# Re-slotting the FFN work (hidden activations, both GEMMs, final combine) and the ACT evacuation copies in the raw-Bass cross-attention plus two-expert FFN pipeline

A Trainium2 kernel in raw Bass, reviewed for correctness before it was run.

## The reference

~~~python
import numpy as np
import jax
import jax.numpy as jnp
def _softmax(x, axis=-1):
    return jax.nn.softmax(x, axis=axis)
def _gelu(x):
    return jax.nn.gelu(x, approximate=True)
def _silu(x):
    return jax.nn.silu(x)
def _sigmoid(x):
    return jax.nn.sigmoid(x)
def _layernorm(x, axis=-1, eps=1e-05):
    m = jnp.mean(x, axis=axis, keepdims=True)
    v = jnp.var(x, axis=axis, keepdims=True)
    return (x - m) / jnp.sqrt(v + eps)
def _scatter_add(tgt, idx, src, axis=0):
    return tgt.at[idx].add(src)
def _segment_sum(src, seg, n):
    return jax.ops.segment_sum(src, seg, n)
kernel_name = 'mk_xattn_ffn_d1_seqx_r8_6cfca1'
def setup_inputs(seed: int=0):
    np.random.seed(seed)
    _w = jnp.asarray
    def _rec_inputs():
        import jax
        import jax.numpy as jnp
        _rk = jax.random.key(seed)
        x = 7.22e-05 + 1 * jax.random.normal(jax.random.fold_in(_rk, 1), (16, 128, 256), jnp.float32)
        _lenS = 128 - jax.random.randint(jax.random.fold_in(_rk, 7), (16,), 0, max(1, 128 // 4) + 1, jnp.int32)
        _lenS2 = 128 - jax.random.randint(jax.random.fold_in(_rk, 8), (16,), 0, max(1, 128 // 4) + 1, jnp.int32)
        _ctx_2048P = jax.random.normal(jax.random.fold_in(_rk, 11), (16, 16, 256), jnp.float32)
        _ctx_2048c = jax.random.dirichlet(jax.random.fold_in(_rk, 511), 0.3 * jnp.ones((16,), jnp.float32), (16, 128))
        _ctx_2048t = jnp.einsum('bsk,bkd->bsd', _ctx_2048c, _ctx_2048P)
        _ctx_2048t = _ctx_2048t * jax.lax.rsqrt(jnp.mean(jnp.square(_ctx_2048t)) + 1e-12) * 0.953939
        ctx_2048 = 4.13588e-05 + 0.999923 * (_ctx_2048t + 0.3 * jax.random.normal(jax.random.fold_in(_rk, 611), (16, 128, 256), jnp.float32))
        return (x, ctx_2048)
    x, ctx_2048 = _rec_inputs()
    def _L0_xattn_setup():
        import jax, jax.numpy as jnp
        import numpy as np
        N_HEAD = 8
        key = jax.random.key(seed)
        k1, k2, k3 = jax.random.split(key, 3)
        B, D, L = (4, 128, 256)
        q = jax.random.normal(k1, (B, D, L), dtype=jnp.float32)
        k = jax.random.normal(k2, (B, D, L), dtype=jnp.float32)
        v = jax.random.normal(k3, (B, D, L), dtype=jnp.float32)
        gamma = jnp.ones((), dtype=jnp.float32)
        return {'q': q, 'k': k, 'v': v, 'gamma': gamma}
    _L0_xattn_all = _L0_xattn_setup()
    _L0_xattn_in = {k: v for k, v in _L0_xattn_all.items() if k in ('gamma',)}
    del _L0_xattn_all
    def _L0_ffn_setup():
        import jax, jax.numpy as jnp
        import numpy as np
        H = 256
        key = jax.random.key(seed)
        ks = jax.random.split(key, 10)
        s = 1.0 / np.sqrt(H)
        x = jax.random.normal(ks[0], (4, 256, H), dtype=jnp.float32)
        Wg = jax.random.uniform(ks[1], (2, H), jnp.float32, -s, s)
        W0a = jax.random.uniform(ks[2], (2 * H, H), jnp.float32, -s, s)
        b0a = jax.random.uniform(ks[3], (2 * H,), jnp.float32, -s, s)
        W0b = jax.random.uniform(ks[4], (H, 2 * H), jnp.float32, -s, s)
        b0b = jax.random.uniform(ks[5], (H,), jnp.float32, -s, s)
        W1a = jax.random.uniform(ks[6], (2 * H, H), jnp.float32, -s, s)
        b1a = jax.random.uniform(ks[7], (2 * H,), jnp.float32, -s, s)
        W1b = jax.random.uniform(ks[8], (H, 2 * H), jnp.float32, -s, s)
        b1b = jax.random.uniform(ks[9], (H,), jnp.float32, -s, s)
        return {'x': x, 'Wg': Wg, 'W0a': W0a, 'b0a': b0a, 'W0b': W0b, 'b0b': b0b, 'W1a': W1a, 'b1a': b1a, 'W1b': W1b, 'b1b': b1b}
    _L0_ffn_all = _L0_ffn_setup()
    _L0_ffn_in = {k: v for k, v in _L0_ffn_all.items() if k in ('Wg', 'W0a', 'b0a', 'W0b', 'b0b', 'W1a', 'b1a', 'W1b', 'b1b')}
    del _L0_ffn_all
    return {'x': x, 'ctx_2048': ctx_2048, 'L0_xattn_gamma': _L0_xattn_in['gamma'], 'L0_ffn_Wg': _L0_ffn_in['Wg'], 'L0_ffn_W0a': _L0_ffn_in['W0a'], 'L0_ffn_b0a': _L0_ffn_in['b0a'], 'L0_ffn_W0b': _L0_ffn_in['W0b'], 'L0_ffn_b0b': _L0_ffn_in['b0b'], 'L0_ffn_W1a': _L0_ffn_in['W1a'], 'L0_ffn_b1a': _L0_ffn_in['b1a'], 'L0_ffn_W1b': _L0_ffn_in['W1b'], 'L0_ffn_b1b': _L0_ffn_in['b1b']}
def reference(x, ctx_2048, L0_xattn_gamma, L0_ffn_Wg, L0_ffn_W0a, L0_ffn_b0a, L0_ffn_W0b, L0_ffn_b0b, L0_ffn_W1a, L0_ffn_b1a, L0_ffn_W1b, L0_ffn_b1b):
    import jax
    import jax.numpy as jnp
    def _L0_xattn_ref(q, k, v, gamma):
        import jax, jax.numpy as jnp
        import numpy as np
        N_HEAD = 8
        B, Dq, Lq = q.shape
        Dv, Lk = (v.shape[-2], v.shape[-1])
        h = N_HEAD
        dq = Dq // h
        dv = Dv // h
        qh = q.reshape(B, h, dq, Lq)
        kh = k.reshape(B, h, dq, Lk)
        vh = v.reshape(B, h, dv, Lk)
        scale = 1.0 / jnp.sqrt(jnp.asarray(dq, dtype=q.dtype))
        qk = jnp.einsum('bhdq,bhdl->bhql', qh, kh) * scale
        sm = jax.nn.softmax(qk, axis=-1)
        ret = jnp.einsum('bhql,bhdl->bhdq', sm, vh)
        ret = ret.reshape(B, Dv, Lq)
        return gamma * ret
    def _L0_ffn_ref(x, Wg, W0a, b0a, W0b, b0b, W1a, b1a, W1b, b1b):
        import jax, jax.numpy as jnp
        import numpy as np
        H = 256
        scores = jax.nn.softmax(jnp.einsum('bsh,eh->bse', x, Wg), axis=-1)
        top_expert = jnp.argmax(scores, axis=-1)
        h0 = jax.nn.gelu(jnp.einsum('bsh,fh->bsf', x, W0a) + b0a, approximate=False)
        out0 = jnp.einsum('bsf,hf->bsh', h0, W0b) + b0b
        h1 = jax.nn.relu(jnp.einsum('bsh,fh->bsf', x, W1a) + b1a)
        out1 = jnp.einsum('bsf,hf->bsh', h1, W1b) + b1b
        mask0 = (top_expert == 0).astype(x.dtype)[..., None]
        return out0 * mask0 + out1 * (1.0 - mask0)
    x = x + _L0_xattn_ref(_layernorm(x, axis=-1), ctx_2048, ctx_2048, L0_xattn_gamma)
    x = x + _L0_ffn_ref(_layernorm(x, axis=-1), L0_ffn_Wg, L0_ffn_W0a, L0_ffn_b0a, L0_ffn_W0b, L0_ffn_b0b, L0_ffn_W1a, L0_ffn_b1a, L0_ffn_W1b, L0_ffn_b1b)
    return x
_drawn_inputs = setup_inputs
def setup_inputs(seed=0):
    import zlib
    import numpy as np
    out = dict(_drawn_inputs(seed))
    spreads = {}
    factors = {'L0_ffn_b0a': 6.217, 'L0_ffn_b0b': 2.916, 'L0_ffn_b1a': 5.067, 'L0_ffn_b1b': 2.784}
    for name, (base, spread) in spreads.items():
        noise = np.random.default_rng([zlib.crc32(name.encode()), seed]).standard_normal(out[name].shape)
        drawn = base * np.exp(spread * noise) if base else spread * noise
        out[name] = jnp.asarray(drawn.astype(out[name].dtype))
    for name, factor in factors.items():
        out[name] = (out[name] * factor).astype(out[name].dtype)
    return out
~~~

## The kernel before

This version passed the check below.

~~~python
from contextlib import ExitStack
import concourse.bass as bass
from concourse import mybir
F32 = mybir.dt.float32
F32R = mybir.dt.float32r
BF16 = mybir.dt.bfloat16
ACT = mybir.ActivationFunctionType
ALU = mybir.AluOpType
AX = mybir.AxisListType
B, C, L = 16, 128, 256
HEADS = 8
DH = C // HEADS
LC = L // 128
EXPERTS = 2
HID = 2 * L
HM = HID // 128
UNITS = EXPERTS * HM
EPS = 1e-5
SCALE = float(DH) ** -0.5
PAIRS = HEADS // 2
SLOTS = B * PAIRS
Q_PART = (1, 1, 0)
K_PART = (2, 3, 2)
STACK = DH * len(Q_PART)
ROWS = STACK + 2
STACK_INC = 2 * len(Q_PART) * 16
LEAD = 7
AHEAD = 4
EARLY = {2: -5, 3: -2}
QK = 3
XV = 4
X1 = 8
def build(nc, qkin, xvin, w1, w2, b1, b2, wg, gamma, out):
    with ExitStack() as stack:
        def sb(name, shape, dt=F32):
            return stack.enter_context(nc.sbuf_tensor(name, shape, dt))
        def pb(name, shape, dt=F32):
            return stack.enter_context(nc.psum_tensor(name, shape, dt))
        def sem(name):
            return stack.enter_context(nc.semaphore(name))
        qk = sb("qk", [128, QK, 2, L])
        parts = sb("parts", [128, 2, 4, L], F32R)
        qkst = sb("qkst", [128, 4, PAIRS, 2, L], F32R)
        xv = sb("xv", [128, XV, 2, L])
        vt = sb("vt", [128, 2, LC * HEADS, 32])
        w1t = sb("w1t", [128, LC, EXPERTS, HID])
        w2t = sb("w2t", [128, UNITS, L])
        b1t = sb("b1t", [128, UNITS])
        wgb = sb("wgb", [128, EXPERTS, L])
        wgd = sb("wgd", [128, L])
        gam = sb("gam", [128, 1])
        identf = sb("identf", [128, 128])
        onesb = sb("onesb", [128, 128], BF16)
        power = sb("power", [128, 1])
        bias_f = sb("bias_f", [128, EXPERTS * L])
        bias_r = sb("bias_r", [128, EXPERTS * L])
        bias_p = sb("bias_p", [128, 3, EXPERTS * L], BF16)
        bias_rows = sb("bias_rows", [128, EXPERTS * L], BF16)
        mv1 = sb("mv1", [128, 2, 16])
        mv2 = sb("mv2", [128, 2, 16])
        nmax = sb("nmax", [128, 2, LC, 2, PAIRS])
        mhigh = sb("mhigh", [HEADS, 2, L], F32R)
        mlow = sb("mlow", [HEADS, 2, L], F32R)
        P = sb("P", [128, 2, PAIRS, 2, LC, L])
        ods = sb("ods", [128, 2, L])
        rden = sb("rden", [128, LC * HEADS])
        attT = sb("attT", [128, LC, C])
        x1 = sb("x1", [128, X1, L])
        xn = sb("xn", [128, 2, L])
        gate_prod = sb("gate_prod", [128, L])
        lead = sb("lead", [128, X1])
        mask = sb("mask", [128, X1, EXPERTS])
        xnT = sb("xnT", [128, 2, LC, 2 * C])
        hid = sb("hid", [128, UNITS, 2 * C])
        yt = sb("yt", [128, 2, L])
        y = sb("y", [128, 2, L])
        smax = pb("smax", [128, 2, LC, L])
        st = pb("st", [128, 2, LC, L])
        od = pb("od", [128, 2 * L])
        ff = [pb(f"ff{n}", [128, 2, 2 * C]) for n in range(2)]
        tr = pb("tr", [128, 2, LC, 128])
        s_qk = [sem(f"s_qk{n}") for n in range(QK)]
        s_xv = [sem(f"s_xv{n}") for n in range(XV)]
        s_w1, s_w2, s_small = sem("s_w1"), sem("s_w2"), sem("s_small")
        s_stk = [sem(f"s_stk{n}") for n in range(4)]
        s_mst = [sem(f"s_mst{n}") for n in range(4)]
        s_st = [sem(f"s_st{n}") for n in range(2)]
        s_const, s_ones, s_kones, s_kones_p, s_bias, s_wgd, s_vones = map(
            sem, ("s_const", "s_ones", "s_kones", "s_kones_p", "s_bias", "s_wgd", "s_vones"))
        s_stat1, s_aggr1, s_var1, s_rstd1, s_qn = map(sem, ("s_stat1", "s_aggr1", "s_var1", "s_rstd1", "s_qn"))
        s_hi, s_lo, s_k0hi, s_k0lo = map(sem, ("s_hi", "s_lo", "s_k0hi", "s_k0lo"))
        s_smax, s_max, s_mT, s_mhi, s_mrow = map(sem, ("s_smax", "s_max", "s_mT", "s_mhi", "s_mrow"))
        s_sc, s_exp, s_vt, s_pv = map(sem, ("s_sc", "s_exp", "s_vt", "s_pv"))
        s_ods, s_odT, s_rden, s_attT, s_aT, s_x1 = map(
            sem, ("s_ods", "s_odT", "s_rden", "s_attT", "s_aT", "s_x1"))
        s_stat2, s_aggr2, s_var2, s_rstd2, s_xn = map(sem, ("s_stat2", "s_aggr2", "s_var2", "s_rstd2", "s_xn"))
        s_lead, s_mask = sem("s_lead"), sem("s_mask")
        s_xT, s_xTc = sem("s_xT"), sem("s_xTc")
        s_g1, s_hid, s_g2 = sem("s_g1"), sem("s_hid"), sem("s_g2")
        s_y0, s_y = sem("s_y0"), sem("s_y")
        block = stack.enter_context(nc.Block())
        def prepared(n):
            return [c for c in range(2, B) if EARLY.get(c, PAIRS * (c - AHEAD) + 2) == n]
        def stack_copy(eng, c, e, r):
            qp, kp = Q_PART[r], K_PART[r]
            eng.dma_start(qkst[64 * e + DH * r:64 * e + DH * (r + 1), c % 4, :, :, :].bitcast(F32),
                          parts[64 * e:64 * e + 64, c % 2, qp:kp + 1:kp - qp, :].bitcast(F32)
                          ).then_inc(s_stk[c % 4], 16)
        @block.sync
        def _(sp):
            def load_qk(c):
                if c >= QK:
                    sp.wait_ge(s_lo, c - QK + 1)
                sp.dma_start(qk[:, c % QK, :, :].rearrange("p n l -> p (n l)"), qkin[c]).then_inc(s_qk[c % QK], 16)
            def load_xv(c):
                if c >= XV:
                    sp.wait_ge(s_x1, c - XV + 1)
                sp.dma_start(xv[:, c % XV, :, :].rearrange("p n l -> p (n l)"), xvin[c]).then_inc(s_xv[c % XV], 16)
            def stacks(c):
                if c >= 4:
                    sp.wait_ge(s_sc, PAIRS * (c - 3))
                for r in range(3):
                    sp.wait_ge((s_hi, s_lo, s_lo)[r], c + 1)
                    for e in range(2):
                        stack_copy(sp, c, e, r)
            def max_rows(c):
                for n, part in enumerate((mhigh, mlow)):
                    sp.wait_ge((s_mhi, s_mrow)[n], c + 1)
                    sp.dma_start(qkst[STACK + n:STACK + n + 65:64, c % 4, :, 0, :].bitcast(F32),
                                 part[:, c % 2, :].bitcast(F32)).then_inc(s_mst[c % 4], 16)
            def store(b):
                sp.wait_ge(s_y, b + 1)
                sp.dma_start(out[b], y[:, b % 2, :]).then_inc(s_st[b % 2], 16)
            load_qk(0)
            load_qk(1)
            sp.wait_ge(s_kones, 1)
            sp.wait_ge(s_kones_p, 1)
            sp.wait_ge(s_hi, 1)
            sp.wait_ge(s_k0hi, 1)
            stack_copy(sp, 0, 0, 0)
            sp.wait_ge(s_k0lo, 1)
            stack_copy(sp, 0, 0, 1)
            sp.wait_ge(s_lo, 1)
            stack_copy(sp, 0, 0, 2)
            load_qk(2)
            stacks(1)
            sp.dma_start(wgb[:, :, :].rearrange("p a c -> p (a c)"), wg.partition_broadcast(128)).then_inc(s_small, 16)
            sp.dma_start(bias_f[:, :], b2.partition_broadcast(128)).then_inc(s_small, 16)
            sp.dma_start(gam[:, :], gamma.partition_broadcast(128)).then_inc(s_small, 16)
            sp.dma_start(b1t[:, :], b1).then_inc(s_small, 16)
            max_rows(0)
            load_xv(0)
            load_qk(3)
            stacks(2)
            load_xv(1)
            load_qk(4)
            sp.dma_start(w1t[:, :, :, :].rearrange("p a e f -> p (a e f)"), w1).then_inc(s_w1, 16)
            sp.dma_start(w2t[:, :, :].rearrange("p u l -> p (u l)"), w2).then_inc(s_w2, 16)
            load_xv(2)
            max_rows(1)
            stacks(3)
            load_qk(5)
            for b in range(B):
                if 1 <= b and b + 1 < B:
                    max_rows(b + 1)
                if b + 3 < B:
                    load_xv(b + 3)
                if b + 4 < B:
                    stacks(b + 4)
                if b + 6 < B:
                    load_qk(b + 6)
                if b >= 5:
                    store(b - 5)
            for b in range(B - 5, B):
                store(b)
            for n in range(2):
                sp.wait_ge(s_st[n], 16 * (B // 2))
        @block.gpsimd
        def _(pool):
            def rstd(b, mv, s_var, s_rstd):
                pool.wait_ge(s_var, b + 1)
                pool.tensor_tensor(mv[:, b % 2, 11:12], mv[:, b % 2, 10:11], power[:, :], ALU.pow).then_inc(s_rstd, 1)
            def low(c):
                pool.wait_ge(s_hi, c + 1)
                pool.tensor_tensor(parts[:, c % 2, 0:4:3, :], qk[:, c % QK, :, :], parts[:, c % 2, 1:3, :],
                                   ALU.subtract).then_inc(s_lo, 1)
            def pad_values(b):
                pool.wait_ge(s_xv[b % XV], 16 * (b // XV + 1))
                if b >= 2:
                    pool.wait_ge(s_pv, b - 1)
                pool.tensor_copy(vt[:, b % 2, :, 0:DH], xv[:, b % XV, 1, :].rearrange("p (h d) -> p h d", d=DH)).then_inc(s_vt, 1)
            def masks(b):
                pool.wait_ge(s_lead, b + 1)
                for e, op in enumerate((ALU.is_ge, ALU.is_lt)):
                    pool.tensor_scalar(mask[:, b % X1, e:e + 1], lead[:, b % X1:b % X1 + 1], 0.0, None,
                                       op).then_inc(s_mask, 1)
            pool.memset(power[:, :], -0.5).then_inc(s_const, 1)
            pool.wait_ge(s_const, 1)
            pool.memset(qkst[96:128, :, :, 1, :].rearrange("p s j l -> p (s j) l").bitcast(F32), 1.0).then_inc(s_kones_p, 1)
            pool.wait_ge(s_kones_p, 1)
            pool.wait_ge(s_k0hi, 1)
            pool.tensor_tensor(parts[:, 0, 3, :], qk[:, 0, 1, :], parts[:, 0, 2, :], ALU.subtract).then_inc(s_k0lo, 1)
            rstd(0, mv1, s_var1, s_rstd1)
            rstd(1, mv1, s_var1, s_rstd1)
            pool.memset(identf[:, :], 0.0).then_inc(s_const, 1)
            pool.wait_ge(s_const, 2)
            pool.affine_select(out=identf[:, :], in_=identf[:, :], compare_op=ALU.not_equal, fill=1.0,
                               base=0, pattern=[[-1, 128]], channel_multiplier=1).then_inc(s_const, 1)
            low(1)
            pool.memset(vt[:, :, :, DH:].rearrange("p s h d -> p (s h) d"), 0.0).then_inc(s_vones, 1)
            pool.wait_ge(s_vones, 1)
            pool.memset(vt[:, :, :, DH:DH + 1].rearrange("p s h d -> p (s h) d"), 1.0).then_inc(s_vones, 1)
            pool.wait_ge(s_vones, 2)
            for n in range(-LEAD, SLOTS):
                b, j = divmod(n, PAIRS)
                for c in prepared(n):
                    rstd(c, mv1, s_var1, s_rstd1)
                    low(c)
                if n == -1:
                    pad_values(0)
                if b < 0:
                    continue
                if j == 2 and b + 1 < B:
                    pad_values(b + 1)
                if j == 0 and b >= 2:
                    rstd(b - 2, mv2, s_var2, s_rstd2)
                if j == 2 and b >= 2:
                    masks(b - 2)
            rstd(B - 2, mv2, s_var2, s_rstd2)
            masks(B - 2)
            rstd(B - 1, mv2, s_var2, s_rstd2)
            masks(B - 1)
        @block.vector
        def _(dve):
            def moments(b, src, mv, s_stat, s_aggr, s_var):
                m = mv[:, b % 2, :]
                dve.bn_stats(m[:, 0:6], src).then_inc(s_stat, 1)
                dve.wait_ge(s_stat, b + 1)
                dve.bn_aggr(m[:, 8:10], m[:, 0:6]).then_inc(s_aggr, 1)
                dve.wait_ge(s_aggr, b + 1)
                dve.tensor_scalar_add(m[:, 10:11], m[:, 9:10], EPS).then_inc(s_var, 1)
            def moments1(c):
                dve.wait_ge(s_qk[c % QK], 16 * (c // QK + 1))
                moments(c, qk[:, c % QK, 0, :], mv1, s_stat1, s_aggr1, s_var1)
            def q_norm(c):
                m = mv1[:, c % 2, :]
                dve.wait_ge(s_rstd1, c + 1)
                dve.tensor_scalar(qk[:, c % QK, 0, :], qk[:, c % QK, 0, :], m[:, 8:9], m[:, 11:12],
                                  ALU.subtract, ALU.mult).then_inc(s_qn, 1)
            def take_max(c, j):
                dve.wait_ge(s_smax, PAIRS * c + j + 1)
                if j == 0 and c >= 2:
                    dve.wait_ge(s_mT, c - 1)
                dve.tensor_reduce(nmax[:, c % 2, :, :, j].rearrange("p a e -> p e a"), smax[:, :, :, :], AX.X, ALU.max,
                                  negate=True).then_inc(s_max, 1)
            def max_parts(c):
                dve.wait_ge(s_mhi, c + 1)
                if c >= 2:
                    dve.wait_ge(s_mst[(c - 2) % 4], 32 * ((c - 2) // 4 + 1))
                dve.tensor_tensor(mlow[:, c % 2, :], tr[0:HEADS, 1, :, :].rearrange("p a t -> p (a t)"),
                                  mhigh[:, c % 2, :], ALU.subtract).then_inc(s_mrow, 1)
            def normalise(b):
                dve.wait_ge(s_odT, b + 1)
                by_head = od[:, :].rearrange("p (n d) -> p n d", d=32)
                dve.reciprocal(rden[:, :], by_head[:, :, DH]).then_inc(s_rden, 1)
                dve.wait_ge(s_rden, b + 1)
                dve.tensor_tensor(attT[:, :, :].rearrange("p a (h d) -> p (a h) d", d=DH), by_head[:, :, 0:DH],
                                  rden[:, :].unsqueeze(2).to_broadcast([128, LC * HEADS, DH]),
                                  ALU.mult).then_inc(s_attT, 1)
            def residual(b):
                dve.wait_ge(s_aT, b + 1)
                if b == 0:
                    dve.wait_ge(s_small, 64)
                dve.wait_ge(s_xv[b % XV], 16 * (b // XV + 1))
                if b >= X1:
                    dve.wait_ge(s_y, b - X1 + 1)
                dve.scalar_tensor_tensor(out=x1[:, b % X1, :], in0=od[:, 0:L], scalar=gam[:, 0:1], in1=xv[:, b % XV, 0, :],
                                         op0=ALU.mult, op1=ALU.add).then_inc(s_x1, 1)
            def moments2(b):
                dve.wait_ge(s_x1, b + 1)
                moments(b, x1[:, b % X1, :], mv2, s_stat2, s_aggr2, s_var2)
            def x_norm(b):
                m = mv2[:, b % 2, :]
                dve.wait_ge(s_rstd2, b + 1)
                if b >= 2:
                    dve.wait_ge(s_xT, b - 1)
                dve.tensor_scalar(xn[:, b % 2, :], x1[:, b % X1, :], m[:, 8:9], m[:, 11:12],
                                  ALU.subtract, ALU.mult).then_inc(s_xn, 1)
            def gate(b):
                dve.wait_ge(s_xn, b + 1)
                if b == 0:
                    dve.wait_ge(s_wgd, 1)
                dve.tensor_tensor_reduce(out=gate_prod[:, :], in0=xn[:, b % 2, :], in1=wgd[:, :], scale=1.0,
                                         scalar=0.0, op0=ALU.mult, op1=ALU.add,
                                         accum_out=lead[:, b % X1:b % X1 + 1]).then_inc(s_lead, 1)
            def final(b):
                t = b % 2
                dve.wait_ge(s_g2, b + 1)
                dve.wait_ge(s_mask, 2 * (b + 1))
                dve.scalar_tensor_tensor(out=yt[:, t, :], in0=ff[t][:, 0, :], scalar=mask[:, b % X1, 0:1],
                                         in1=x1[:, b % X1, :], op0=ALU.mult, op1=ALU.add).then_inc(s_y0, 1)
                dve.wait_ge(s_y0, b + 1)
                if b >= 2:
                    dve.wait_ge(s_st[t], 16 * (b // 2))
                dve.scalar_tensor_tensor(out=y[:, t, :], in0=ff[t][:, 1, :], scalar=mask[:, b % X1, 1:2],
                                         in1=yt[:, t, :], op0=ALU.mult, op1=ALU.add).then_inc(s_y, 1)
            def gate_and_bias():
                dve.memset(onesb[:, :], 1.0).then_inc(s_ones, 1)
                dve.memset(bias_rows[:, :], 0.0).then_inc(s_ones, 1)
                dve.wait_ge(s_small, 64)
                dve.tensor_tensor(wgd[:, :], wgb[:, 0, :], wgb[:, 1, :], ALU.subtract).then_inc(s_wgd, 1)
                dve.tensor_copy(bias_p[:, 0, :], bias_f[:, :]).then_inc(s_bias, 1)
                dve.wait_ge(s_bias, 1)
                dve.tensor_tensor(bias_r[:, :], bias_f[:, :], bias_p[:, 0, :], ALU.subtract).then_inc(s_bias, 1)
                dve.wait_ge(s_bias, 2)
                dve.tensor_copy(bias_p[:, 1, :], bias_r[:, :]).then_inc(s_bias, 1)
                dve.wait_ge(s_bias, 3)
                dve.tensor_tensor(bias_p[:, 2, :], bias_r[:, :], bias_p[:, 1, :], ALU.subtract).then_inc(s_bias, 1)
                dve.wait_ge(s_bias, 4)
                dve.wait_ge(s_ones, 2)
                for n in range(3):
                    dve.tensor_copy(bias_rows[32 * n:32 * n + 1, :], bias_p[32 * n:32 * n + 1, n, :]).then_inc(s_bias, 1)
            dve.memset(qkst[32:64, :, :, 1, :].rearrange("p s j l -> p (s j) l").bitcast(F32), 1.0).then_inc(s_kones, 1)
            moments1(0)
            q_norm(0)
            dve.wait_ge(s_qn, 1)
            dve.tensor_copy(parts[:, 0, 1, :], qk[:, 0, 0, :]).then_inc(s_hi, 1)
            dve.wait_ge(s_hi, 1)
            dve.tensor_tensor(parts[:, 0, 0, :], qk[:, 0, 0, :], parts[:, 0, 1, :], ALU.subtract).then_inc(s_lo, 1)
            moments1(1)
            q_norm(1)
            for n in range(-LEAD, SLOTS):
                b, j = divmod(n, PAIRS)
                c, k = divmod(n + LEAD, PAIRS)
                if c < B:
                    take_max(c, k)
                for p in prepared(n):
                    moments1(p)
                for p in prepared(n - 1):
                    q_norm(p)
                if k == 0 and 1 <= c <= B:
                    max_parts(c - 1)
                if n == -1:
                    gate_and_bias()
                if j == 0 and b >= 2:
                    residual(b - 2)
                    moments2(b - 2)
                    if b >= 6 and b % 2 == 0:
                        final(b - 5)
                if j == 1 and b >= 2:
                    x_norm(b - 2)
                    gate(b - 2)
                if j == 3 and b >= 1:
                    normalise(b - 1)
                    if b >= 5 and b % 2:
                        final(b - 5)
            residual(B - 2)
            moments2(B - 2)
            final(B - 5)
            x_norm(B - 2)
            gate(B - 2)
            normalise(B - 1)
            residual(B - 1)
            moments2(B - 1)
            x_norm(B - 1)
            gate(B - 1)
            for b in range(B - 4, B):
                final(b)
        @block.scalar
        def _(act):
            def high(c):
                act.wait_ge(s_qn, c + 1)
                if c >= 2:
                    act.wait_ge(s_stk[(c - 2) % 4], STACK_INC * ((c - 2) // 4 + 1))
                act.activation(parts[:, c % 2, 1:3, :], qk[:, c % QK, :, :], ACT.Copy).then_inc(s_hi, 1)
            def exp(b, j):
                if j == 0 and b >= 2:
                    act.wait_ge(s_pv, b - 1)
                act.wait_ge(s_sc, PAIRS * b + j + 1)
                act.activation(P[:, b % 2, j, :, :, :].rearrange("p e a l -> p (e a l)"),
                               st[:, :, :, :].rearrange("p e a l -> p (e a l)"), ACT.Exp,
                               scale=SCALE).then_inc(s_exp, 1)
            def copy_max(c):
                if c >= 2:
                    act.wait_ge(s_mst[(c - 2) % 4], 32 * ((c - 2) // 4 + 1))
                act.wait_ge(s_mT, c + 1)
                act.activation(mhigh[:, c % 2, :], tr[0:HEADS, 1, :, :].rearrange("p a t -> p (a t)"),
                               ACT.Copy).then_inc(s_mhi, 1)
            def copy_od(b):
                act.wait_ge(s_pv, b + 1)
                act.activation(ods[:, :, :].rearrange("p g l -> p (g l)"), od[:, :], ACT.Copy).then_inc(s_ods, 1)
            def copy_xT(b):
                act.wait_ge(s_xT, b + 1)
                act.activation(xnT[:, b // 2 % 2, :, b % 2 * C:(b % 2 + 1) * C], tr[:, 0, :, :],
                               ACT.Copy).then_inc(s_xTc, 1)
            def hidden(i, u):
                if u % 2 == 0:
                    act.wait_ge(s_g1, UNITS // 2 * i + u // 2 + 1)
                if u == 0 and i:
                    act.wait_ge(s_g2, 2 * i)
                act.activation(hid[:, u, :], ff[u // 2 % 2][:, u % 2, :],
                               ACT.Gelu if u < HM else ACT.Relu, bias=b1t[:, u:u + 1]).then_inc(s_hid, 1)
            act.wait_ge(s_qk[0], 16)
            act.activation(parts[:, 0, 2, :], qk[:, 0, 1, :], ACT.Copy).then_inc(s_k0hi, 1)
            act.wait_ge(s_kones, 1)
            act.wait_ge(s_kones_p, 1)
            act.wait_ge(s_hi, 1)
            act.wait_ge(s_k0hi, 1)
            stack_copy(act, 0, 1, 0)
            act.wait_ge(s_k0lo, 1)
            stack_copy(act, 0, 1, 1)
            act.wait_ge(s_lo, 1)
            stack_copy(act, 0, 1, 2)
            high(1)
            for n in range(-LEAD, SLOTS):
                b, j = divmod(n, PAIRS)
                c, k = divmod(n + LEAD, PAIRS)
                if b >= 0:
                    exp(b, j)
                if k == 0 and 1 <= c <= B:
                    copy_max(c - 1)
                for p in prepared(n - 2):
                    high(p)
                if j == 0 and b >= 5 and b % 2:
                    for u in range(6, 8):
                        hidden((b - 5) // 2, u)
                if j == 1 and b >= 1:
                    if b >= 4 and b % 2 == 0:
                        if b == 4:
                            act.wait_ge(s_small, 64)
                        for u in range(4):
                            hidden((b - 4) // 2, u)
                    copy_od(b - 1)
                if j == 3 and b >= 2:
                    copy_xT(b - 2)
                    if b >= 4 and b % 2 == 0:
                        for u in range(4, 6):
                            hidden((b - 4) // 2, u)
            for u in range(4):
                hidden(B // 2 - 2, u)
            copy_od(B - 1)
            copy_xT(B - 2)
            for u in range(4, 8):
                hidden(B // 2 - 2, u)
            copy_xT(B - 1)
            for u in range(UNITS):
                hidden(B // 2 - 1, u)
        @block.tensor
        def _(pe):
            def maxima(c, j):
                s = c % 4
                if j == 0:
                    pe.wait_ge(s_stk[s], STACK_INC * (c // 4 + 1))
                if c or j:
                    pe.wait_ge(s_max, PAIRS * c + j)
                for a in range(LC):
                    for e in range(2):
                        rows = slice(64 * e, 64 * e + STACK)
                        mm = pe.matmul(smax[:, e, a, :], qkst[rows, s, j, 0, a * 128:(a + 1) * 128],
                                       qkst[rows, s, j, 1, :], start=True, stop=True)
                mm.then_inc(s_smax, 1)
            def scores(b, j):
                s = b % 4
                if j == 0:
                    pe.wait_ge(s_mst[s], 32 * (b // 4 + 1))
                if b or j:
                    pe.wait_ge(s_exp, PAIRS * b + j)
                for a in range(LC):
                    for e in range(2):
                        rows = slice(64 * e, 64 * e + ROWS)
                        mm = pe.matmul(st[:, e, a, :], qkst[rows, s, j, 1, a * 128:(a + 1) * 128],
                                       qkst[rows, s, j, 0, :], start=True, stop=True)
                mm.then_inc(s_sc, 1)
            def values(b):
                pe.wait_ge(s_exp, PAIRS * (b + 1))
                pe.wait_ge(s_vt, b + 1)
                if b:
                    pe.wait_ge(s_x1, b)
                for e in range(2):
                    for a in range(LC):
                        for j in range(PAIRS):
                            mm = pe.matmul(od[32 * j:32 * j + 32, e * L:(e + 1) * L], vt[:, b % 2, HEADS * a + PAIRS * e + j, :],
                                           P[:, b % 2, j, e, a, :], start=a == 0, stop=a == LC - 1)
                mm.then_inc(s_pv, 1)
            def transpose_od(b):
                pe.wait_ge(s_ods, b + 1)
                for a in range(LC):
                    for e in range(2):
                        mm = pe.transpose(od[:, (2 * a + e) * 128:(2 * a + e + 1) * 128],
                                          ods[:, e, a * 128:(a + 1) * 128], identf[:, :])
                mm.then_inc(s_odT, 1)
            def transpose_att(b):
                pe.wait_ge(s_attT, b + 1)
                for a in range(LC):
                    mm = pe.transpose(od[:, a * 128:(a + 1) * 128], attT[:, a, :], identf[:, :])
                mm.then_inc(s_aT, 1)
            def transpose_max(c, after):
                pe.wait_ge(s_max, PAIRS * (c + 1))
                if after:
                    pe.wait_ge(s_xTc, after)
                if c:
                    pe.wait_ge(s_mrow, c)
                for a in range(LC):
                    mm = pe.transpose(tr[0:HEADS, 1, a, :], nmax[:, c % 2, a, :, :].rearrange("p e j -> p (e j)"),
                                      identf[:, :])
                mm.then_inc(s_mT, 1)
            def transpose_x(b, after):
                pe.wait_ge(s_xn, b + 1)
                if b:
                    pe.wait_ge(s_xTc, b)
                pe.wait_ge(s_mrow, after)
                for a in range(LC):
                    mm = pe.transpose(tr[:, 0, a, :], xn[:, b % 2, a * 128:(a + 1) * 128], identf[:, :])
                mm.then_inc(s_xT, 1)
            def gemm1(i, u):
                e, m = divmod(u, HM)
                if u == 0:
                    pe.wait_ge(s_xTc, 2 * i + 2)
                    if i == 0:
                        pe.wait_ge(s_w1, 16)
                if u in (0, 2) and i:
                    pe.wait_ge(s_y, 2 * i - 1 + u // 2)
                if u >= 4 and u % 2 == 0:
                    pe.wait_ge(s_hid, UNITS * i + u - 2)
                for a in range(LC):
                    mm = pe.matmul(ff[u // 2 % 2][:, u % 2, :], w1t[:, a, e, m * 128:(m + 1) * 128],
                                   xnT[:, i % 2, a, :], start=a == 0, stop=a == LC - 1)
                if u % 2:
                    mm.then_inc(s_g1, 1)
            def gemm2(b, units):
                t = b % 2
                if 0 in units:
                    if b == 0:
                        pe.wait_ge(s_w2, 16)
                        pe.wait_ge(s_bias, 7)
                        pe.wait_ge(s_ones, 2)
                    pe.wait_ge(s_hid, UNITS * (b // 2) + (UNITS if t else UNITS - 2))
                    pe.matmul(ff[t][:, :, :], onesb[:, :], bias_rows[:, :], start=True, stop=False)
                for u in units:
                    if u == UNITS - 2 and t == 0:
                        pe.wait_ge(s_hid, UNITS * (b // 2 + 1))
                    mm = pe.matmul(ff[t][:, u // HM, :], hid[:, u, t * C:(t + 1) * C],
                                   w2t[:, u, :], start=False, stop=u == UNITS - 1)
                if UNITS - 1 in units:
                    mm.then_inc(s_g2, 1)
            for n in range(-LEAD, SLOTS):
                b, j = divmod(n, PAIRS)
                c, k = divmod(n + LEAD, PAIRS)
                if b >= 0:
                    scores(b, j)
                if c < B:
                    maxima(c, k)
                if k == 0 and 1 <= c <= B:
                    if c == 1:
                        pe.wait_ge(s_const, 3)
                    transpose_max(c - 1, max(0, b - 2))
                even = b >= 4 and b % 2 == 0
                odd = b >= 5 and b % 2
                if j == 0:
                    if b >= 2:
                        transpose_att(b - 2)
                    if even:
                        for u in range(0, 4):
                            gemm1((b - 4) // 2, u)
                    if odd:
                        gemm2(b - 5, range(0, 5))
                if j == 1 and b >= 1:
                    if b == 1:
                        pe.wait_ge(s_vones, 2)
                    values(b - 1)
                if j == 2:
                    if b >= 2:
                        transpose_x(b - 2, min(b + 2, B))
                    if even:
                        for u in range(4, 6):
                            gemm1((b - 4) // 2, u)
                    if odd:
                        gemm2(b - 5, range(5, 8))
                        gemm2(b - 4, range(0, 2))
                if j == 3 and b >= 1:
                    transpose_od(b - 1)
                    if even:
                        for u in range(6, 8):
                            gemm1((b - 4) // 2, u)
                    if odd:
                        gemm2(b - 4, range(2, 8))
            transpose_att(B - 2)
            for u in range(0, 4):
                gemm1(B // 2 - 2, u)
            values(B - 1)
            transpose_x(B - 2, B)
            transpose_od(B - 1)
            for u in range(4, 8):
                gemm1(B // 2 - 2, u)
            transpose_att(B - 1)
            gemm2(B - 4, range(0, 8))
            gemm2(B - 3, range(0, 4))
            transpose_x(B - 1, B)
            gemm2(B - 3, range(4, 8))
            for u in range(UNITS):
                gemm1(B // 2 - 1, u)
            for b in range(B - 2, B):
                gemm2(b, range(0, 8))
def kernel(x, ctx_2048, L0_xattn_gamma, L0_ffn_Wg, L0_ffn_W0a, L0_ffn_b0a, L0_ffn_W0b, L0_ffn_b0b,
           L0_ffn_W1a, L0_ffn_b1a, L0_ffn_W1b, L0_ffn_b1b):
    import concourse.bacc as bacc
    import numpy as np
    from concourse.bass_utils import run_bass_kernel_spmd
    f = np.ascontiguousarray
    ctx = np.asarray(ctx_2048)
    x = np.asarray(x)
    qk = np.stack([x, ctx], axis=2).reshape(B, 2, PAIRS, DH, 2, L).transpose(0, 1, 3, 2, 4, 5)
    v = ctx.reshape(B, HEADS, DH, LC, 128).transpose(0, 4, 3, 1, 2).reshape(B, 128, L)
    xv = np.stack([x, v], axis=2)
    w1 = np.stack([np.asarray(L0_ffn_W0a), np.asarray(L0_ffn_W1a)])
    w1 = w1.reshape(EXPERTS, HID, LC, 128).transpose(3, 2, 0, 1)
    w2 = np.stack([np.asarray(L0_ffn_W0b), np.asarray(L0_ffn_W1b)])
    w2 = w2.reshape(EXPERTS, L, HM, 128).transpose(3, 0, 2, 1)
    b1 = np.stack([np.asarray(L0_ffn_b0a), np.asarray(L0_ffn_b1a)]).reshape(UNITS, 128).T
    b2 = np.stack([np.asarray(L0_ffn_b0b), np.asarray(L0_ffn_b1b)])
    arrays = {
        "qk": f(qk.reshape(B, 128, -1)), "xv": f(xv.reshape(B, 128, -1)),
        "w1": f(w1.reshape(128, -1)), "w2": f(w2.reshape(128, -1)), "b1": f(b1),
        "b2": f(b2.reshape(-1)), "wg": f(np.asarray(L0_ffn_Wg).reshape(-1)),
        "gamma": f(np.asarray(L0_xattn_gamma).reshape(1)),
    }
    nc = bacc.Bacc("TRN2", target_bir_lowering=False, num_devices=1)
    args = [nc.dram_tensor(f"in_{n}", a.shape, F32, kind="ExternalInput").ap() for n, a in arrays.items()]
    out = nc.dram_tensor("out", (B, C, L), F32, kind="ExternalOutput").ap()
    build(nc, *args, out)
    r = run_bass_kernel_spmd(nc, [{f"in_{n}": a for n, a in arrays.items()}], core_ids=[0])
    return r.results[0]["out"]
~~~

## The change

The change redistributes the feed-forward work over the four slots of each batch so that both GEMMs come in even blocks of four units and the ScalarE activations follow them more closely. All four pairs of hidden units for a batch pair now run inside the even batch. `copy_od` and, from batch 4 on, `copy_max` move to slot 2 between the hidden halves. VectorE runs `final` earlier so that the two `ff` banks are released sooner for the next GEMM.

~~~diff
--- before.py
+++ after.py
@@ -342,19 +342,19 @@
                     max_parts(c - 1)
                 if n == -1:
                     gate_and_bias()
                 if j == 0 and b >= 2:
+                    if b >= 6 and b % 2 == 0:
+                        final(b - 5)
                     residual(b - 2)
                     moments2(b - 2)
-                    if b >= 6 and b % 2 == 0:
-                        final(b - 5)
                 if j == 1 and b >= 2:
                     x_norm(b - 2)
                     gate(b - 2)
                 if j == 3 and b >= 1:
                     normalise(b - 1)
-                    if b >= 5 and b % 2:
-                        final(b - 5)
+                if j == 1 and b >= 5 and b % 2:
+                    final(b - 5)
             residual(B - 2)
             moments2(B - 2)
             final(B - 5)
             x_norm(B - 2)
@@ -416,27 +416,30 @@
                 b, j = divmod(n, PAIRS)
                 c, k = divmod(n + LEAD, PAIRS)
                 if b >= 0:
                     exp(b, j)
-                if k == 0 and 1 <= c <= B:
-                    copy_max(c - 1)
                 for p in prepared(n - 2):
                     high(p)
-                if j == 0 and b >= 5 and b % 2:
-                    for u in range(6, 8):
-                        hidden((b - 5) // 2, u)
-                if j == 1 and b >= 1:
-                    if b >= 4 and b % 2 == 0:
+                if k == 0 and 1 <= c <= B and b < 4:
+                    copy_max(c - 1)
+                if j == 1 and b >= 4:
+                    if b % 2 == 0:
                         if b == 4:
                             act.wait_ge(s_small, 64)
                         for u in range(4):
                             hidden((b - 4) // 2, u)
-                    copy_od(b - 1)
-                if j == 3 and b >= 2:
-                    copy_xT(b - 2)
+                if j == 2 and b >= 1:
                     if b >= 4 and b % 2 == 0:
                         for u in range(4, 6):
                             hidden((b - 4) // 2, u)
+                    copy_od(b - 1)
+                    if b >= 4 and b + 2 <= B:
+                        copy_max(b + 1)
+                    if b >= 4 and b % 2 == 0:
+                        for u in range(6, 8):
+                            hidden((b - 4) // 2, u)
+                if j == 3 and b >= 2:
+                    copy_xT(b - 2)
             for u in range(4):
                 hidden(B // 2 - 2, u)
             copy_od(B - 1)
             copy_xT(B - 2)
@@ -562,29 +565,27 @@
                     if even:
                         for u in range(0, 4):
                             gemm1((b - 4) // 2, u)
                     if odd:
-                        gemm2(b - 5, range(0, 5))
+                        gemm2(b - 5, range(4, 8))
                 if j == 1 and b >= 1:
                     if b == 1:
                         pe.wait_ge(s_vones, 2)
                     values(b - 1)
                 if j == 2:
                     if b >= 2:
                         transpose_x(b - 2, min(b + 2, B))
                     if even:
-                        for u in range(4, 6):
+                        for u in range(4, 8):
                             gemm1((b - 4) // 2, u)
                     if odd:
-                        gemm2(b - 5, range(5, 8))
-                        gemm2(b - 4, range(0, 2))
+                        gemm2(b - 4, range(0, 4))
                 if j == 3 and b >= 1:
                     transpose_od(b - 1)
                     if even:
-                        for u in range(6, 8):
-                            gemm1((b - 4) // 2, u)
+                        gemm2(b - 4, range(0, 4))
                     if odd:
-                        gemm2(b - 4, range(2, 8))
+                        gemm2(b - 4, range(4, 8))
             transpose_att(B - 2)
             for u in range(0, 4):
                 gemm1(B // 2 - 2, u)
             values(B - 1)
~~~

## The check

The check is the build for the chip, then a run in the instruction-level simulator with its race detector on. The run must end, and the outputs must be finite and agree with the reference within bounds. The ways it can end:

A. it passes
B. a data race: two accesses to the same memory (SBUF, PSUM or DRAM) that nothing orders, a PSUM bank conflict among them
C. a semaphore race: a wait that different increments can meet, or an increment or clear that is not ordered with a wait and can change what the wait sees
D. deadlock or hang: instructions wait on each other for ever, whether the build finds the cycle, the simulator stops, or the run times out
E. NaN or inf turns up in an output or on the way
F. wrong values: finite, but they differ from the reference by more than the check allows
G. a read of memory that was never written or still holds another tile's data, or an access out of bounds
H. the build refuses the kernel: no space, an operand or instruction that the hardware rules do not allow, or a check of the builder such as low-precision accumulation
I. the chip stops the program with an error

## The review, before the run

Indexing: with `LEAD = 7`, slot (b, j=1) has c = b+2 and k = 0. There PE issues `transpose_max(b+1)` and DVE issues `max_parts(b+1)`. ACT used to issue `copy_max(b+1)` in the same slot, ahead of any hidden unit.

**Least trusted place: slot (4,2), the first trip with FFN work in it.** The diff moves `copy_max(b + 1)` for b >= 4 into ACT's j == 2 block, behind `hidden((b - 4) // 2, u)` for u = 4, 5 and behind `copy_od(b - 1)`. The waits with b = 4 and i = 0 are as follows.

- ACT, after `exp(4,2)`: `hidden(0,4)` runs `act.wait_ge(s_g1, UNITS // 2 * i + u // 2 + 1)`, which is s_g1 >= 3. `s_g1` is raised only by odd units (`if u % 2: mm.then_inc(s_g1, 1)`). Slot (4,0) issues `gemm1` for u = 0..3, giving 2. The third increment is `gemm1(0,5)`.
- PE, slot (4,2): `scores(4,2)` and `maxima(6,1)` can run. Next comes `transpose_x(2, min(6, 16))`, and only after it `for u in range(4, 8): gemm1(...)`. `transpose_x` holds `pe.wait_ge(s_mrow, after)` with after = 6, and also `s_xn >= 3`.
- DVE, slot (4,1): `s_mrow` reaches 6 only from `max_parts(5)`, which begins with `dve.wait_ge(s_mhi, c + 1)`, so s_mhi >= 6. `x_norm(2)`, which would bring `s_xn` to 3, stands behind it in the same queue.
- `s_mhi`: the `b < 4` branch issues `copy_max(0)` to `copy_max(4)` at n = -3, 1, 5, 9, 13, giving 5. The sixth is `copy_max(5)`, on ACT behind `hidden(0,4)`.

This closes a cycle. `hidden(0,4)` needs `gemm1(0,5)`, which is behind `transpose_x(2,6)`. That needs `max_parts(5)`, which needs `copy_max(5)`, which is behind `hidden(0,4)`. Each engine issues its own program in order, and TensorE's LDWEIGHTS pull-ahead does not move a matmul past an unmet semaphore wait. No other instruction raises `s_g1`, `s_mrow` or `s_mhi`. In the old order `copy_max(5)` came ahead of any hidden unit in ACT's slot (4,1), so the chain was open.

**Whether anything fails earlier.**
- ACT at n = -3: `high(2)` now precedes `copy_max(0)`. It needs `q_norm(2)` (DVE at n = -4) and `s_stk[0] >= 96`. Both come before any consumer of `copy_max(0)`, so this is safe.
- `copy_od(b-1)` at j == 2 still waits `s_pv`. The old `ods` was read by `transpose_od(b-2)`, which PE issues before `values(b-1)`. The new data is read behind `s_ods`. Safe.
- `od` bank: values, copy, transposes, normalise and residual stay chained by `s_pv`, `s_ods`, `s_odT`, `s_attT`, `s_aT`, `s_x1`. Safe.
- `tr` bank: `transpose_max` waits `s_xTc` and `s_mrow`; `transpose_x` waits `s_mrow`. No PE write meets a reader. The strictness of that guard is what makes the moved copy matter.
- `ff` banks: `hidden(0,0..3)` reads after `s_g1` = 1 and 2, with both units of each bank complete. Safe as far as the run gets.
- The slot (4,1) prerequisites `s_xTc >= 2`, `s_max >= 24`, `s_mrow >= 5` and `s_x1 >= 3` are all met, so the engines do reach the cycle.
- `final` moves concern b >= 5 and are never reached.
- Shapes, dtypes, allocations and arithmetic are untouched, so nothing new arises for the builder's operand rules, unwritten reads or numerics.

Chances: A 2%, B 2%, C 0.5%, D 94%, E 0.3%, F 0.5%, G 0.3%, H 0.3%, I 0.1%.

Forecast: D

## The result

The version deadlocked.

~~~text
DeadlockException: Deadlock detected!
simulate(): machine quiescent with 10 timeline(s) still parked — deadlock:
  core 0 I-1408: parked on SemWait { wait: SyncWait { sync_type: semaphore, id: 160, ant_name: Some("s_g1"), wait_mode: sem_ge_imm, wait_value: Some(3), wait_reg: None }, receive_overhead_ns: 8 }
  core 0 I-1409: parked on DeviceAcquire { device: Engine { engine: Activation, component: WAIT_STAGE }, role: OTHER, parts: DeviceParts { mask: 65535, mode: 0 } }
  core 0 I-1411: parked on DeviceAcquire { device: Engine { engine: Activation, component: WAIT_STAGE }, role: OTHER, parts: DeviceParts { mask: 65535, mode: 0 } }
  core 0 I-1413: parked on DeviceAcquire { device: Engine { engine: Activation, component: WAIT_STAGE }, role: OTHER, parts: DeviceParts { mask: 65535, mode: 0 } }
  core 0 I-182: parked on SemWait { wait: SyncWait { sync_type: semaphore, id: 139, ant_name: Some("s_mhi"), wait_mode: sem_ge_imm, wait_value: Some(6), wait_reg: None }, receive_overhead_ns: 0 }
  core 0 I-2100: parked on SemWait { wait: SyncWait { sync_type: semaphore, id: 155, ant_name: Some("s_xn"), wait_mode: sem_ge_imm, wait_value: Some(3), wait_reg: None }, receive_overhead_ns: 12 }
  core 0 I-442: parked on SemWait { wait: SyncWait { sync_type: semaphore, id: 129, ant_name: Some("s_var1"), wait_mode: sem_ge_imm, wait_value: Some(9), wait_reg: None }, receive_overhead_ns: 35 }
  core 0 I-444: parked on DeviceAcquire { device: Engine { engine: Pool, component: WAIT_STAGE }, role: OTHER, parts: DeviceParts { mask: 65535, mode: 0 } }
  core 0 I-446: parked on DeviceAcquire { device: Engine { engine: Pool, component: WAIT_STAGE }, role: OTHER, parts: DeviceParts { mask: 65535, mode: 0 } }
  core 0 I-779: parked on SemWait { wait: SyncWait { sync_type: semaphore, id: 139, ant_name: Some("s_mhi"), wait_mode: sem_ge_imm, wait_value: Some(6), wait_reg: None }, receive_overhead_ns: 11 }
  Core 0: DVE waits for ACT, ACT waits for PE, PE waits for DVE.
  Core 0: DVE is stuck at I-779 (EventSemaphore, just before kernel.py:260): s_mhi (Sem139) is 5 and must be >= 6. ACT I-1414 (Activation, kernel.py:387) would add 1, but comes 4 instructions after I-1408, where ACT is stuck; 10 more instructions would add to it.
  Core 0: ACT is stuck at I-1408 (Activation, kernel.py:401): s_g1 (Sem160) is 2 and must be >= 3. PE I-2107 (Matmult, kernel.py:529) would add 1, but comes 6 instructions after I-2100, where PE is stuck; 29 more instructions would add to it.
[cut]
~~~

## The repair

A later version passed the same check. Against the failing version:

~~~diff
--- before.py
+++ after.py
@@ -338,7 +338,7 @@
                     moments1(p)
                 for p in prepared(n - 1):
                     q_norm(p)
-                if k == 0 and 1 <= c <= B:
+                if (k == 0 and b < 4 or k == 1 and b >= 4) and 1 <= c <= B:
                     max_parts(c - 1)
                 if n == -1:
                     gate_and_bias()
@@ -428,14 +428,11 @@
                         for u in range(4):
                             hidden((b - 4) // 2, u)
                 if j == 2 and b >= 1:
-                    if b >= 4 and b % 2 == 0:
-                        for u in range(4, 6):
-                            hidden((b - 4) // 2, u)
                     copy_od(b - 1)
                     if b >= 4 and b + 2 <= B:
                         copy_max(b + 1)
                     if b >= 4 and b % 2 == 0:
-                        for u in range(6, 8):
+                        for u in range(4, 8):
                             hidden((b - 4) // 2, u)
                 if j == 3 and b >= 2:
                     copy_xT(b - 2)
@@ -572,13 +569,13 @@
                         pe.wait_ge(s_vones, 2)
                     values(b - 1)
                 if j == 2:
-                    if b >= 2:
-                        transpose_x(b - 2, min(b + 2, B))
                     if even:
                         for u in range(4, 8):
                             gemm1((b - 4) // 2, u)
                     if odd:
                         gemm2(b - 4, range(0, 4))
+                    if b >= 2:
+                        transpose_x(b - 2, min(b + 2, B))
                 if j == 3 and b >= 1:
                     transpose_od(b - 1)
                     if even:
~~~

## Which parts matter

Each of these was run through the same check:

- the repair without its part at lines 341 to 341 (from `if k == 0 and 1 <= c <= B:`) of the failing version: passed the check
- only the part of the repair at lines 431 to 433 (from `if b >= 4 and b % 2 == 0:`) of the failing version: read memory that it had not written, or went out of bounds ("RuntimeError: Attempt to read data for sbuf tensor hid (id: 39) accessed memory that's uninitialized")
- the repair without its part at lines 431 to 433 (from `if b >= 4 and b % 2 == 0:`) of the failing version: failed with a data race ("RaceCondition: Single-core race (core 0) / WRITE(hid) without proper synchronization with prior op WRITE(hid) which is Activation instruction #45, but this WRITE is only synchronized with Activation instructions through #41. / Prior Instruction I-1408 : ACT Activation wait:S[s_g1]>=3 out=[dt.float32@hid_set+1024:[[2048, 128], [1, 256]]] in=[dt.float32@ff0_set:[[512, 128], [1, 256]], dt.float32@b1t_set+4:[[8, 128], [1, 1]], 1, 0] func=ActivationFunctionType.Relu  update:S[s_hid]++1")
- the repair without its part at lines 438 to 438 (from `for u in range(6, 8):`) of the failing version: read memory that it had not written, or went out of bounds ("RuntimeError: Attempt to read data for sbuf tensor hid (id: 39) accessed memory that's uninitialized")
- the repair without its part at lines 575 to 576 (from `if b >= 2:`) of the failing version: failed with a data race ("PsumBankConflict: PSUM bank conflict (core 0): Activation READ(tr) and the earlier PE WRITE(tr) both use PSUM bank 7, partitions 0-31, and nothing orders them: the earlier instruction is PE instruction #1160 and engine Activation is only synchronized with PE instructions through #1158. Two engines may not access one 2048-byte PSUM bank within the same 32-partition quadrant at the same time, reads included and whether or not their bytes overlap (here partitions 0-127 on PE and 0-127 on Activation): the bank is one single-ported RAM per partition and the h")
- only the part of the repair at lines 341 to 341 (from `if k == 0 and 1 <= c <= B:`) of the failing version: deadlocked, as before

## Why

The fault is a wait cycle over three engines. It comes from where the change places ACT's work relative to PE's order.

Code order on each engine, from the lines after the change:
- ACT, slot (4,2): `hidden(0,4)`, `hidden(0,5)`, `copy_od(3)`, then `copy_max(5)`.
- PE, slot (4,2): `transpose_x(2, 6)`, then `gemm1(0,4)` and `gemm1(0,5)`.
- DVE, slot (4,1): `max_parts(5)`, then `x_norm(2)`.

Who waits for whom:
- `hidden(0,4)` needs s_g1 >= 4*0 + 4//2 + 1 = 3. Slot (4,0) gives 2 (u = 1 and 3). The third increment belongs to `gemm1(0,5)`, behind `transpose_x(2, 6)`.
- `transpose_x(2, 6)` needs s_xn >= 3 and then s_mrow >= 6. The first comes from `x_norm(2)`, behind `max_parts(5)`; the second comes from `max_parts(5)` itself.
- `max_parts(5)` needs s_mhi >= 6. The `b < 4` branch runs `copy_max` at n = -3, 1, 5, 9, 13, which gives 5. The sixth is `copy_max(5)`, behind `hidden(0,4)`.

The tool prints the same ring: "DVE waits for ACT, ACT waits for PE, PE waits for DVE". It shows s_mhi at 5 against 6 and s_g1 at 2 against 3. PE stands at I-2100 on s_xn >= 3. Before the change, ACT issued `copy_max(5)` in slot (4,1), ahead of every hidden unit. The other parked semaphore waits look like followers: s_var1 >= 9 fits Pool's `rstd(8)`, and the other s_mhi >= 6 (I-182) fits `max_rows(5)` on the sync queue.

The repair opens the ring in two places.
- Deleting lines 431 to 433 and widening line 438 to `range(4, 8)` is one move. Units 4 and 5 now follow `copy_max(b + 1)`, so `copy_max(5)` no longer stands behind `hidden(0,4)`. With only the deletion, the run got past the deadlock and stopped at an unwritten read of `hid`: units 4 and 5 of that batch pair were then not computed. The repair without the new range failed the same way.
- Moving `transpose_x` behind the GEMM blocks puts `gemm1(0,5)` ahead of the wait on s_xn and s_mrow. In the repair without the deletion, units 4 and 5 stay ahead of `copy_max(5)` and are also written again later. That run ended in a race on `hid`, with I-1408 as the prior write, so I-1408 had got through.

Both cuts change the real order; neither hides a check.

Line 341, which delays `max_parts`, has no part in the cure. The repair passes without it, and with it alone the kernel still deadlocks. That fits the code: `x_norm(2)` would then run, but PE would stop at s_mrow >= 6.

The run that kept lines 575 to 576 ended in a bank conflict on `tr`. It is best read as `transpose_x` issued twice, at the old and the new place, so it does not show that the move is needed.

By the code, the ACT move alone (431 to 433 with 438) should open the ring, and so should the `transpose_x` move alone. Neither was run, so the evidence does not settle which is the smallest repair.

## On a chip

The fault would hang the chip too: each engine runs its own instruction stream and meets the others only through semaphores, and every instruction still to come that raises s_g1, s_xn, s_mrow or s_mhi stands behind a blocked one on its own engine. The Trainium skill's page "Debugging Trainium Hangs" lists an unsatisfiable set of semaphore waits among the causes of kernel hangs, and there the execute would end in a timeout. This rests on the code and that page; no chip run is shown.

## The review in hindsight

The review named the cause and the letter. The deciding step was counting `copy_max` calls under the new `b < 4` branch: "at n = -3, 1, 5, 9, 13, giving 5". It then saw that the sixth sits "on ACT behind `hidden(0,4)`". Together with the count of two s_g1 increments from slot (4,0), this gave the two values the tool prints, 5 against 6 and 2 against 3.

It listed both unmet waits of `transpose_x(2, 6)`, s_mrow first and s_xn as a second, and noted that `x_norm(2)` stands behind `max_parts(5)`. The tool shows PE parked on s_xn, the wait that comes first in the code. The later run with only line 341 changed deadlocked as well, which fits s_mrow closing the same ring. Either wait leads back to `max_parts(5)` in the failing version, so one would have done for the forecast; both matter when judging a repair.

Its remark that the run would reach this slot without an earlier failure was also borne out. No real flaw stands out.

## What to carry to other kernels

When work is moved between slots of a hand-scheduled kernel, write out each engine's order for the first trip with the new work. For every wait, find the instruction that raises the semaphore to that value and what stands in front of it on its own engine. Follow every wait of a blocked instruction: here the run that let `x_norm` go first still deadlocked, and the code has a second wait, on s_mrow. Move a call as one deletion plus one insertion; the runs with half a move ended in an unwritten read, a double write and a bank conflict.
